# Deeper software pipeline for the attention-pooling kernel: six-slot input ring, layer 2 split into steps over two periods, single-buffered first activation, re-timed softmax and output stages

A Trainium2 kernel in raw Bass, reviewed for correctness before it was run.

## The reference

~~~python
import numpy as np
import jax
import jax.numpy as jnp
def _softmax(x, axis=-1):
    return jax.nn.softmax(x, axis=axis)
def _gelu(x):
    return jax.nn.gelu(x, approximate=True)
def _silu(x):
    return jax.nn.silu(x)
def _sigmoid(x):
    return jax.nn.sigmoid(x)
def _layernorm(x, axis=-1, eps=1e-05):
    m = jnp.mean(x, axis=axis, keepdims=True)
    v = jnp.var(x, axis=axis, keepdims=True)
    return (x - m) / jnp.sqrt(v + eps)
def _scatter_add(tgt, idx, src, axis=0):
    return tgt.at[idx].add(src)
def _segment_sum(src, seg, n):
    return jax.ops.segment_sum(src, seg, n)
kernel_name = 'mk_rec_standalone_d1_rec_r8_a3606c'
def setup_inputs(seed: int=0):
    np.random.seed(seed)
    _w = jnp.asarray
    def _rec_inputs():
        import jax
        import jax.numpy as jnp
        _rk = jax.random.key(seed)
        r_queries = -0.00154741 + 1.00114 * jax.random.normal(jax.random.fold_in(_rk, 1), (2048, 128), jnp.float32)
        r_user_behaviors = -0.00010897 + 0.999902 * jax.random.normal(jax.random.fold_in(_rk, 2), (2048, 200, 128), jnp.float32)
        r_masks = jax.random.randint(jax.random.fold_in(_rk, 3), (2048, 200), 0, 2, jnp.int32)
        return (r_queries, r_user_behaviors, r_masks)
    r_queries, r_user_behaviors, r_masks = _rec_inputs()
    def _L0_rec_setup():
        import jax, jax.numpy as jnp
        import numpy as np
        NEG_LARGE = -2.0 ** 32 + 1.0
        key = jax.random.key(seed)
        ks = jax.random.split(key, 8)
        B, L, D = (256, 200, 64)
        H1, H2 = (80, 40)
        queries = jax.random.normal(ks[0], (B, 2 * D), dtype=jnp.float32)
        user_behaviors = jax.random.normal(ks[1], (B, L, 2 * D), dtype=jnp.float32)
        masks = jax.random.randint(ks[2], (B, L), 0, 2, dtype=jnp.int32)
        s = 1.0 / np.sqrt(8 * D)
        w1 = jax.random.uniform(ks[3], (8 * D, H1), minval=-s, maxval=s, dtype=jnp.float32)
        b1 = jnp.zeros((H1,), jnp.float32)
        s2 = 1.0 / np.sqrt(H1)
        w2 = jax.random.uniform(ks[4], (H1, H2), minval=-s2, maxval=s2, dtype=jnp.float32)
        b2 = jnp.zeros((H2,), jnp.float32)
        s3 = 1.0 / np.sqrt(H2)
        w3 = jax.random.uniform(ks[5], (H2, 1), minval=-s3, maxval=s3, dtype=jnp.float32)
        b3 = jnp.zeros((1,), jnp.float32)
        return {'queries': queries, 'user_behaviors': user_behaviors, 'masks': masks, 'w1': w1, 'b1': b1, 'w2': w2, 'b2': b2, 'w3': w3, 'b3': b3}
    _L0_rec_all = _L0_rec_setup()
    _L0_rec_in = {k: v for k, v in _L0_rec_all.items() if k in ('w1', 'b1', 'w2', 'b2', 'w3', 'b3')}
    del _L0_rec_all
    return {'r_queries': r_queries, 'r_user_behaviors': r_user_behaviors, 'r_masks': r_masks, 'L0_rec_w1': _L0_rec_in['w1'], 'L0_rec_b1': _L0_rec_in['b1'], 'L0_rec_w2': _L0_rec_in['w2'], 'L0_rec_b2': _L0_rec_in['b2'], 'L0_rec_w3': _L0_rec_in['w3'], 'L0_rec_b3': _L0_rec_in['b3']}
def reference(r_queries, r_user_behaviors, r_masks, L0_rec_w1, L0_rec_b1, L0_rec_w2, L0_rec_b2, L0_rec_w3, L0_rec_b3):
    import jax
    import jax.numpy as jnp
    def _L0_rec_ref(queries, user_behaviors, masks, w1, b1, w2, b2, w3, b3):
        import jax, jax.numpy as jnp
        import numpy as np
        NEG_LARGE = -2.0 ** 32 + 1.0
        B, L, twoD = user_behaviors.shape
        q = jnp.broadcast_to(queries[:, None, :], (B, L, twoD))
        feats = jnp.concatenate([q, user_behaviors, q - user_behaviors, q * user_behaviors], axis=-1)
        h = jax.nn.sigmoid(jnp.einsum('blf,fh->blh', feats, w1) + b1)
        h = jax.nn.sigmoid(jnp.einsum('blh,hk->blk', h, w2) + b2)
        scores = jnp.einsum('blk,ko->blo', h, w3) + b3
        valid = (masks != 0)[:, :, None]
        scores = jnp.where(valid, scores, NEG_LARGE)
        attn = jax.nn.softmax(scores, axis=1)
        return jnp.sum(attn * user_behaviors, axis=1)
    y = _L0_rec_ref(r_queries, r_user_behaviors, r_masks, L0_rec_w1, L0_rec_b1, L0_rec_w2, L0_rec_b2, L0_rec_w3, L0_rec_b3)
    return y
_drawn_inputs = setup_inputs
def setup_inputs(seed=0):
    import zlib
    import numpy as np
    out = dict(_drawn_inputs(seed))
    spreads = {'L0_rec_b1': (0.0, 0.8), 'L0_rec_b2': (0.0, 0.8)}
    factors = {'r_queries': 7.184, 'L0_rec_w1': 3.929, 'L0_rec_w2': 3.992, 'L0_rec_w3': 4.194}
    for name, (base, spread) in spreads.items():
        noise = np.random.default_rng([zlib.crc32(name.encode()), seed]).standard_normal(out[name].shape)
        drawn = base * np.exp(spread * noise) if base else spread * noise
        out[name] = jnp.asarray(drawn.astype(out[name].dtype))
    for name, factor in factors.items():
        out[name] = (out[name] * factor).astype(out[name].dtype)
    return out
~~~

## The kernel before

This version passed the check below.

~~~python
import concourse.bass as bass
from concourse import mybir
from contextlib import ExitStack
USERS, L, D = 2048, 200, 128
H1, H2 = 80, 40
G = 16
S = 128 // G
R = L // S
GROUPS = USERS // G
UNROLL = 4
TURNS = GROUPS // UNROLL
DEPTH = 3
GC = G * L
NEG_LARGE = -2.0 ** 32
TB = 4
T_CHUNKS = [(a, min(a + TB, R)) for a in range(0, R, TB)]
NT = len(T_CHUNKS)
PAIRS = G // 2
QUARTERS = 4
QU = G // QUARTERS
L2_CHUNKS = [(0, 9), (9, 17), (17, 25)]
N2 = len(L2_CHUNKS)
COLT = 4
W2_TOP = 13
L2_AT = [(2, 1), (2, 2), (2, 3)]
PROD_AT = (2, 4)
L3_AT = (2, 5)
PMAX_AT = (3, 0)
NEG_MAX_AT = (3, 1)
EXP_AT = (3, 1)
F_AT = (3, 2)
ACC_AT = (3, 3)
SUM_AT = (3, 4)
OUT_AT = (3, 5)
C_IDENT, C_BLOCK, C_SEL, C_AUG2, C_AUG3, C_END = 0, 128, 144, 160, 160 + 81, 160 + 81 + 41
def pooling_program(nc, x, qT, masks, w1, b1, w2, b2, w3, b3, consts, out):
    fp32, fp16, int32 = mybir.dt.float32, mybir.dt.float16, mybir.dt.int32
    ALU, ACT, AX = mybir.AluOpType, mybir.ActivationFunctionType, mybir.AxisListType
    x_v = x.rearrange("(g u) (s r) d -> g (u s) (r d)", u=G, s=S)
    out_v = out.rearrange("(g u) d -> g u d", u=G)
    def reached(g, n):
        return not isinstance(g, int) or g >= n
    def live(g):
        return not isinstance(g, int) or 0 <= g < GROUPS
    def due(p, at, j):
        return j == at[1] and live(p - at[0])
    def periods(eng, period):
        for k in range(UNROLL):
            period(k, k)
        with eng.Fori(1, TURNS) as i:
            for k in range(UNROLL):
                period(i * UNROLL + k, k)
        for k in range(DEPTH):
            period(GROUPS + k, k)
    with ExitStack() as ctx:
        def sb(name, shape, dt=fp32):
            return ctx.enter_context(nc.sbuf_tensor(name, shape, dt))
        def sem(name):
            return ctx.enter_context(nc.semaphore(name))
        con = sb("con", [128, C_END])
        ident = con[:, C_IDENT:C_IDENT + 128]
        block16 = con[:, C_BLOCK:C_BLOCK + G]
        sel = con[:, C_SEL:C_SEL + G]
        aug2 = con[0:H1 + 1, C_AUG2:C_AUG2 + H1 + 1]
        aug3 = con[0:H2 + 1, C_AUG3:C_AUG3 + H2 + 1]
        q_all = sb("q_all", [128, USERS])
        w1_sb = sb("w1_sb", [128, 4, H1])
        w_qac = sb("w_qac", [128, H1])
        w_xbc = sb("w_xbc", [128, H1])
        b1_sb = sb("b1_sb", [H1, 1])
        w2_in = sb("w2_in", [H1 + 1, H2])
        w2_f = sb("w2_f", [H1 + 1, H2])
        w2_parts = sb("w2_parts", [H1 + 1, 2, H2], fp16)
        w2_top = sb("w2_top", [128, 4])
        w2_scale = sb("w2_scale", [128, 2])
        w3_in = sb("w3_in", [H2 + 1, 1])
        w3_wide = sb("w3_wide", [H2 + 1, 128])
        w3_b = sb("w3_b", [128, H2 + 1])
        bias_all = sb("bias_all", [H1, USERS])
        valid_i = sb("valid_i", [128, GROUPS * R], int32)
        valid_all = valid_i[:, :].bitcast(fp32)
        minus_one = sb("minus_one", [1, 1])
        one_row = sb("one_row", [1, 128])
        xs = sb("xs", [128, UNROLL, R, D])
        xT = sb("xT", [128, 2, G, R, S])
        wb = sb("wb", [128, 2, G, H1])
        bias = sb("bias", [H1, 2, G])
        t1 = sb("t1", [H1, 2, R, G, S])
        t1_hi = sb("t1_hi", [128, 2, R, G, S], fp16)
        t1_lo = sb("t1_lo", [H1, 2, R, G, S], fp16)
        t2 = sb("t2", [128, 2, R, H2])
        prod = sb("prod", [128, R, H2])
        score = sb("score", [128, 3, R])
        pen = sb("pen", [128, R])
        pmax = sb("pmax", [128, 1])
        umax = sb("umax", [1, G])
        umax_wide = sb("umax_wide", [1, G, S])
        neg_max = sb("neg_max", [128, 1])
        e = sb("e", [128, R])
        e_sum = sb("e_sum", [128, 1])
        e_block = sb("e_block", [128, R, G])
        acc_sb = sb("acc_sb", [128, D])
        recip = sb("recip", [G, 1])
        out_sb = sb("out_sb", [G, UNROLL, D])
        bank = [ctx.enter_context(nc.psum_tensor(f"bank{i}", [128, 512], fp32)) for i in range(8)]
        xT_ps, z1_ps, z2_ps, acc_ps, misc_ps = bank[0:2], bank[2:4], bank[4:6], bank[6], bank[7]
        pmaxT_ps = misc_ps[0:1, 0:128]
        neg_max_ps = misc_ps[:, 128:129]
        den_ps = misc_ps[0:G, 132:133]
        sum_ps = misc_ps[0:G, 256:256 + D]
        in_con, in_q, in_w1, in_small, in_mask = (sem(n) for n in ("in_con", "in_q", "in_w1", "in_small", "in_mask"))
        filled = sem("filled")
        w1_mixed = sem("w1_mixed")
        bias_mm = sem("bias_mm")
        bias_set = sem("bias_set")
        w3_widened = sem("w3_widened")
        w23_mm = sem("w23_mm")
        w2_row_top = sem("w2_row_top")
        w2_topT = sem("w2_topT")
        w2_top_one = sem("w2_top_one")
        w2_top_mm = sem("w2_top_mm")
        w2_step = sem("w2_step")
        w2_ready = sem("w2_ready")
        w3_ready = sem("w3_ready")
        mask_ready = sem("mask_ready")
        x_in = [sem(f"x_in{k}") for k in range(UNROLL)]
        xT_mm = sem("xT_mm")
        xT_out_a = sem("xT_out_a")
        xT_out_v = sem("xT_out_v")
        wb_mul = sem("wb_mul")
        wb_ready = sem("wb_ready")
        bias_ready = sem("bias_ready")
        z1_mm = sem("z1_mm")
        t1_done = sem("t1_done")
        hi_done = sem("hi_done")
        lo_pool = sem("lo_pool")
        lo_dve = sem("lo_dve")
        z2_mm = sem("z2_mm")
        t2_done = sem("t2_done")
        prod_done = sem("prod_done")
        sum_done = sem("sum_done")
        pen_done = sem("pen_done")
        valid_done = sem("valid_done")
        score_done = sem("score_done")
        pmax_done = sem("pmax_done")
        pmaxT_mm = sem("pmaxT_mm")
        umax_done = sem("umax_done")
        umax_wide_done = sem("umax_wide_done")
        neg_max_mm = sem("neg_max_mm")
        neg_max_done = sem("neg_max_done")
        e_done = sem("e_done")
        e_block_done = sem("e_block_done")
        final_mm = sem("final_mm")
        acc_done = sem("acc_done")
        sum_mm = sem("sum_mm")
        recip_done = sem("recip_done")
        out_done = sem("out_done")
        stored = [sem(f"stored{k}") for k in range(UNROLL)]
        DVE_T = (1, 2, 3)
        ACT_T = tuple(j for j in range(NT) if j not in DVE_T)
        POOL_Q = (0, 1, 2)
        DVE_Q = (3,)
        NA, NV = len(ACT_T), len(DVE_T)
        def wait_xT_chunk(eng, g, j):
            if j in ACT_T:
                eng.wait_ge(xT_out_a, g * NA + ACT_T.index(j) + 1)
            else:
                eng.wait_ge(xT_out_v, g * NV + DVE_T.index(j) + 1)
        block = ctx.enter_context(nc.Block())
        @block.sync
        def _(sp):
            sp.dma_start(con[:, :], consts).then_inc(in_con, 16)
            sp.dma_start(w1_sb[:, :, :], w1.rearrange("(c p) h -> p c h", p=128)).then_inc(in_w1, 16)
            sp.dma_start(xs[:, 0, :, :].rearrange("p r d -> p (r d)"), x_v[0, :, :]).then_inc(x_in[0], 16)
            sp.dma_start(q_all[:, :], qT).then_inc(in_q, 16)
            sp.dma_start(b1_sb[:, :], b1.rearrange("(h a) -> h a", a=1)).then_inc(in_small, 16)
            sp.dma_start(w2_in[0:H1, :], w2).then_inc(in_small, 16)
            sp.dma_start(w2_in[H1:H1 + 1, :], b2.rearrange("(a h) -> a h", a=1)).then_inc(in_small, 16)
            sp.dma_start(w3_in[0:H2, :], w3).then_inc(in_small, 16)
            sp.dma_start(w3_in[H2:H2 + 1, :], b3.rearrange("(a h) -> a h", a=1)).then_inc(in_small, 16)
            for k in range(1, UNROLL):
                sp.dma_start(xs[:, k, :, :].rearrange("p r d -> p (r d)"), x_v[k, :, :]).then_inc(x_in[k], 16)
                if k == 1:
                    sp.dma_start(valid_i[:, :], masks).then_inc(in_mask, 16)
            with sp.Fori(1, TURNS) as i:
                for k in range(UNROLL):
                    g = i * UNROLL + k
                    sp.wait_ge(final_mm, g - UNROLL + 1)
                    sp.dma_start(xs[:, k, :, :].rearrange("p r d -> p (r d)"),
                                 x_v[bass.ds(g, 1), :, :].rearrange("a p n -> p (a n)")).then_inc(x_in[k], 16)
                    sp.wait_ge(out_done, g - UNROLL + 1)
                    sp.dma_start(out_v[bass.ds(g - UNROLL, 1), :, :].rearrange("a u d -> u (a d)"),
                                 out_sb[:, k, :]).then_inc(stored[k], 16)
            for k in range(UNROLL):
                sp.wait_ge(out_done, GROUPS - UNROLL + k + 1)
                sp.dma_start(out_v[GROUPS - UNROLL + k, :, :], out_sb[:, k, :]).then_inc(stored[k], 16)
            for k in range(UNROLL):
                sp.wait_ge(stored[k], 16 * TURNS)
        @block.gpsimd
        def _(pool):
            pool.wait_ge(in_w1, 16)
            pool.wait_ge(in_q, 16)
            pool.wait_ge(w1_mixed, 2)
            def period(p, k):
                if live(p):
                    if reached(p, 2):
                        pool.wait_ge(z1_mm, (p - 1) * PAIRS)
                    q_g = q_all[:, bass.ds(p * G, G)]
                    nc.gpsimd.tensor_tensor(wb[:, k % 2, :, :],
                                            w1_sb[:, 3, :].rearrange("p (a h) -> p a h", a=1).broadcast_to([128, G, H1]),
                                            q_g.rearrange("p (u a) -> p u a", a=1).broadcast_to([128, G, H1]),
                                            ALU.mult).then_inc(wb_mul, 1)
                    pool.wait_ge(wb_mul, p + 1)
                    nc.gpsimd.tensor_tensor(wb[:, k % 2, :, :], wb[:, k % 2, :, :],
                                            w_xbc[:, :].rearrange("p (a h) -> p a h", a=1).broadcast_to([128, G, H1]),
                                            ALU.add).then_inc(wb_ready, 1)
                    if reached(p, 2):
                        pool.wait_ge(t1_done, (p - 1) * PAIRS)
                    if isinstance(p, int) and p == 0:
                        pool.wait_ge(bias_set, USERS // 512)
                    nc.gpsimd.tensor_copy(bias[:, k % 2, :], bias_all[:, bass.ds(p * G, G)]).then_inc(bias_ready, 1)
                g, b = p - 1, (k - 1) % 2
                if live(g):
                    for n, m in enumerate(POOL_Q):
                        pool.wait_ge(hi_done, g * QUARTERS + m + 1)
                        if n == 0 and reached(g, 2):
                            pool.wait_ge(z2_mm, (g - 1) * N2)
                        us = slice(m * QU, (m + 1) * QU)
                        nc.gpsimd.tensor_tensor(t1_lo[:, b, :, us, :], t1[:, b, :, us, :], t1_hi[0:H1, b, :, us, :],
                                                ALU.subtract).then_inc(lo_pool, 1)
            periods(pool, period)
        @block.scalar
        def _(act):
            act.wait_ge(w2_step, 4)
            def period(p, k):
                g1, k1 = p - 1, (k - 1) % UNROLL
                g2, k2 = p - 2, (k - 2) % UNROLL
                g3 = p - 3
                for j in range(PAIRS):
                    if due(p, EXP_AT, j):
                        act.wait_ge(neg_max_mm, g3 + 1)
                        nc.scalar.copy(neg_max[:, :], neg_max_ps).then_inc(neg_max_done, 1)
                        act.wait_ge(neg_max_done, g3 + 1)
                        act.wait_ge(score_done, g3 + 1)
                        if reached(g3, 1):
                            act.wait_ge(e_block_done, g3)
                            act.wait_ge(final_mm, g3)
                        nc.scalar.activation(e[:, :], score[:, 2, :], ACT.Exp, bias=neg_max[:, :],
                                             accum_out=e_sum[:, :]).then_inc(e_done, 1)
                    if live(p) and j - 1 in ACT_T:
                        c = j - 1
                        a, z = T_CHUNKS[c]
                        act.wait_ge(xT_mm, p * NT + c + 1)
                        if c == ACT_T[0] and reached(p, 2):
                            act.wait_ge(z1_mm, (p - 1) * PAIRS)
                        nc.scalar.copy(xT[:, k % 2, :, a:z, :].rearrange("d u r s -> d r u s"),
                                       xT_ps[(NT * k + c) % 2][:, 0:(z - a) * 128]
                                       .rearrange("d (r u s) -> d r u s", u=G, s=S)).then_inc(xT_out_a, 1)
                    if live(g1):
                        act.wait_ge(z1_mm, g1 * PAIRS + j + 1)
                        if j == 0:
                            act.wait_ge(bias_ready, g1 + 1)
                            if reached(g1, 2):
                                act.wait_ge(lo_pool, (g1 - 1) * len(POOL_Q))
                                act.wait_ge(lo_dve, (g1 - 1) * len(DVE_Q))
                        for n in range(2):
                            u = 2 * j + n
                            last = nc.scalar.activation(
                                t1[:, k1 % 2, :, u, :],
                                z1_ps[j % 2][0:H1, n * L:(n + 1) * L].rearrange("h (r s) -> h r s", s=S),
                                ACT.Tanh, bias=bias[:, k1 % 2, u:u + 1], scale=0.5)
                        last.then_inc(t1_done, 1)
                    for c, (a, z) in enumerate(L2_CHUNKS):
                        if due(p, L2_AT[c], j):
                            act.wait_ge(z2_mm, g2 * N2 + c + 1)
                            if c == 0 and reached(g2, 2):
                                act.wait_ge(prod_done, g2 - 1)
                            nc.scalar.activation(t2[:, k2 % 2, a:z, :].rearrange("p r h -> p (r h)"),
                                                 z2_ps[(N2 * k2 + c) % 2][:, 0:(z - a) * H2],
                                                 ACT.Tanh, scale=w2_scale[:, 1:2]).then_inc(t2_done, 1)
            periods(act, period)
        @block.vector
        def _(dve):
            nc.vector.memset(t1_hi[64:96, :, :, :, :], 1.0).then_inc(filled, 1)
            nc.vector.memset(acc_ps[:, :], 0.0).then_inc(filled, 1)
            nc.vector.memset(minus_one[:, :], -1.0).then_inc(filled, 1)
            nc.vector.memset(one_row[:, :], 1.0).then_inc(filled, 1)
            nc.vector.memset(w2_top[:, :], 0.0).then_inc(filled, 1)
            dve.wait_ge(in_w1, 16)
            nc.vector.tensor_tensor(w_qac[:, :], w1_sb[:, 0, :], w1_sb[:, 2, :], ALU.add).then_inc(w1_mixed, 1)
            nc.vector.tensor_tensor(w_xbc[:, :], w1_sb[:, 1, :], w1_sb[:, 2, :], ALU.subtract).then_inc(w1_mixed, 1)
            dve.wait_ge(in_small, 80)
            nc.vector.tensor_copy(w3_wide[:, :], w3_in[:, :].broadcast_to([H2 + 1, 128])).then_inc(w3_widened, 1)
            for n in range(USERS // 512):
                dve.wait_ge(bias_mm, n + 1)
                nc.vector.tensor_scalar(bias_all[:, n * 512:(n + 1) * 512], z1_ps[n % 2][0:H1, :],
                                        b1_sb[:, :], 0.5, ALU.add, ALU.mult).then_inc(bias_set, 1)
            dve.wait_ge(w23_mm, 2)
            nc.vector.tensor_copy(w3_b[:, :], z2_ps[1][:, 0:H2 + 1]).then_inc(w3_ready, 1)
            w2_ps = z2_ps[0][0:H1 + 1, 0:H2]
            dve.wait_ge(filled, 5)
            nc.vector.tensor_reduce(w2_top[0:H1 + 1, 0:1], w2_ps, AX.X, ALU.max,
                                    apply_absolute_value=True).then_inc(w2_row_top, 1)
            dve.wait_ge(w2_topT, 1)
            nc.vector.tensor_reduce(w2_top[0:1, 1:2], misc_ps[0:1, 0:128], AX.X, ALU.max).then_inc(w2_top_one, 1)
            dve.wait_ge(w2_top_mm, 1)
            nc.vector.tensor_scalar(w2_top[:, 2:3], misc_ps[:, 128:129], 2.0 ** -90, None, ALU.max).then_inc(w2_step, 1)
            dve.wait_ge(w2_step, 1)
            top_bits, top_exp = w2_top[:, 2:3].bitcast(int32), w2_top[:, 3:4].bitcast(int32)
            nc.vector.tensor_scalar(top_exp, top_bits, 0x7F800000, None, ALU.bitwise_and).then_inc(w2_step, 1)
            dve.wait_ge(w2_step, 2)
            scale, inverse = w2_scale[:, 0:1].bitcast(int32), w2_scale[:, 1:2].bitcast(int32)
            nc.vector.tensor_scalar(scale, top_exp, -1.0, float((2 * 127 + W2_TOP) << 23),
                                    ALU.mult, ALU.add).then_inc(w2_step, 1)
            dve.wait_ge(w2_step, 3)
            nc.vector.tensor_scalar(inverse, scale, -1.0, float((2 * 127 - 1) << 23),
                                    ALU.mult, ALU.add).then_inc(w2_step, 1)
            nc.vector.tensor_scalar(w2_f[:, :], w2_ps, w2_scale[0:H1 + 1, 0:1], None, ALU.mult).then_inc(w2_step, 1)
            dve.wait_ge(w2_step, 5)
            nc.vector.tensor_copy(w2_parts[:, 0, :], w2_f[:, :]).then_inc(w2_step, 1)
            dve.wait_ge(w2_step, 6)
            nc.vector.tensor_tensor(w2_parts[:, 1, :], w2_f[:, :], w2_parts[:, 0, :], ALU.subtract).then_inc(w2_ready, 1)
            dve.wait_ge(in_mask, 16)
            nc.vector.tensor_scalar(valid_all, valid_i[:, :], 0, None, ALU.not_equal).then_inc(mask_ready, 1)
            def period(p, k):
                g1, b1_ = p - 1, (k - 1) % 2
                g2, k2 = p - 2, (k - 2) % UNROLL
                g3, k3 = p - 3, (k - 3) % UNROLL
                for j in range(PAIRS):
                    if due(p, PMAX_AT, j):
                        dve.wait_ge(pmaxT_mm, g3 + 1)
                        nc.vector.tensor_reduce(umax[:, :], pmaxT_ps.rearrange("a (u s) -> a u s", s=S),
                                                AX.X, ALU.max).then_inc(umax_done, 1)
                        dve.wait_ge(umax_done, g3 + 1)
                        if reached(g3, 1):
                            dve.wait_ge(neg_max_mm, g3)
                        nc.vector.tensor_copy(umax_wide[:, :, :],
                                              umax[:, :].rearrange("a (u b) -> a u b", b=1).broadcast_to([1, G, S])
                                              ).then_inc(umax_wide_done, 1)
                    if live(p) and j - 1 in DVE_T:
                        c = j - 1
                        a, z = T_CHUNKS[c]
                        dve.wait_ge(xT_mm, p * NT + c + 1)
                        if c == DVE_T[0] and reached(p, 2):
                            dve.wait_ge(z1_mm, (p - 1) * PAIRS)
                        nc.vector.tensor_copy(xT[:, k % 2, :, a:z, :].rearrange("d u r s -> d r u s"),
                                              xT_ps[(NT * k + c) % 2][:, 0:(z - a) * 128]
                                              .rearrange("d (r u s) -> d r u s", u=G, s=S)).then_inc(xT_out_v, 1)
                    if due(p, EXP_AT, j):
                        dve.wait_ge(e_done, g3 + 1)
                        if reached(g3, 1):
                            dve.wait_ge(final_mm, g3)
                        nc.vector.tensor_tensor(
                            e_block[:, :, :],
                            e[:, :].rearrange("p (r a) -> p r a", a=1).broadcast_to([128, R, G]),
                            block16.rearrange("p (a u) -> p a u", a=1).broadcast_to([128, R, G]),
                            ALU.mult).then_inc(e_block_done, 1)
                    if due(p, ACC_AT, j):
                        dve.wait_ge(final_mm, g3 + 1)
                        if reached(g3, 1):
                            dve.wait_ge(sum_mm, g3)
                        nc.vector.tensor_copy(acc_sb[:, :], acc_ps[:, 0:D]).then_inc(acc_done, 1)
                    if due(p, OUT_AT, j):
                        dve.wait_ge(sum_mm, g3 + 1)
                        nc.vector.reciprocal(recip[:, :], den_ps).then_inc(recip_done, 1)
                        dve.wait_ge(recip_done, g3 + 1)
                        if reached(g3, UNROLL):
                            dve.wait_ge(stored[k3], (g3 - k3) * (16 // UNROLL))
                        nc.vector.tensor_scalar(out_sb[:, k3, :], sum_ps, recip[:, :], None,
                                                ALU.mult).then_inc(out_done, 1)
                    if live(g1) and j % 2 == 1:
                        m = j // 2
                        us = slice(m * QU, (m + 1) * QU)
                        dve.wait_ge(t1_done, g1 * PAIRS + j + 1)
                        if m == 0 and reached(g1, 2):
                            dve.wait_ge(z2_mm, (g1 - 1) * N2)
                        nc.vector.tensor_copy(t1_hi[0:H1, b1_, :, us, :], t1[:, b1_, :, us, :]).then_inc(hi_done, 1)
                        if m in DVE_Q:
                            dve.wait_ge(hi_done, g1 * QUARTERS + m + 1)
                            nc.vector.tensor_tensor(t1_lo[:, b1_, :, us, :], t1[:, b1_, :, us, :],
                                                    t1_hi[0:H1, b1_, :, us, :], ALU.subtract).then_inc(lo_dve, 1)
                    if due(p, PROD_AT, j):
                        dve.wait_ge(t2_done, (g2 + 1) * N2)
                        nc.vector.tensor_tensor(
                            prod[:, :, :], t2[:, k2 % 2, :, :],
                            w3_b[:, 0:H2].rearrange("p (a h) -> p a h", a=1).broadcast_to([128, R, H2]),
                            ALU.mult).then_inc(prod_done, 1)
                    if due(p, L3_AT, j):
                        valid_g = valid_all[:, bass.ds(g2 * R, R)]
                        nc.vector.tensor_scalar(pen[:, :], valid_g, -NEG_LARGE, NEG_LARGE,
                                                ALU.mult, ALU.add).then_inc(pen_done, 1)
                        dve.wait_ge(prod_done, g2 + 1)
                        nc.vector.tensor_reduce(score[:, 0, :], prod[:, :, :], AX.X, ALU.add).then_inc(sum_done, 1)
                        dve.wait_ge(sum_done, g2 + 1)
                        nc.vector.scalar_tensor_tensor(score[:, 1, :], score[:, 0, :], w3_b[:, H2:H2 + 1],
                                                       valid_g, ALU.add, ALU.mult).then_inc(valid_done, 1)
                        dve.wait_ge(valid_done, g2 + 1)
                        dve.wait_ge(pen_done, g2 + 1)
                        if reached(g2, 1):
                            dve.wait_ge(e_done, g2)
                        nc.vector.tensor_tensor(score[:, 2, :], score[:, 1, :], pen[:, :],
                                                ALU.add).then_inc(score_done, 1)
                        dve.wait_ge(score_done, g2 + 1)
                        if reached(g2, 1):
                            dve.wait_ge(pmaxT_mm, g2)
                        nc.vector.tensor_reduce(pmax[:, :], score[:, 2, :], AX.X, ALU.max).then_inc(pmax_done, 1)
            periods(dve, period)
        @block.tensor
        def _(pe):
            pe.wait_ge(in_con, 16)
            pe.wait_ge(filled, 5)
            pe.wait_ge(in_q, 16)
            pe.wait_ge(w1_mixed, 2)
            for n in range(USERS // 512):
                if n >= 2:
                    pe.wait_ge(bias_set, n - 1)
                nc.tensor.matmul(z1_ps[n % 2][0:H1, :], w_qac[:, :], q_all[:, n * 512:(n + 1) * 512],
                                 start=True, stop=True).then_inc(bias_mm, 1)
            pe.wait_ge(in_small, 80)
            nc.tensor.matmul(z2_ps[0][0:H1 + 1, 0:H2], aug2, w2_in[:, :], start=True, stop=True).then_inc(w23_mm, 1)
            pe.wait_ge(w3_widened, 1)
            nc.tensor.matmul(z2_ps[1][:, 0:H2 + 1], w3_wide[:, :], aug3, start=True, stop=True).then_inc(w23_mm, 1)
            pe.wait_ge(w2_row_top, 1)
            nc.tensor.transpose(misc_ps[0:1, 0:128], w2_top[:, 0:1], ident).then_inc(w2_topT, 1)
            pe.wait_ge(w2_top_one, 1)
            nc.tensor.matmul(misc_ps[:, 128:129], one_row[:, :], w2_top[0:1, 1:2], start=True, stop=True).then_inc(w2_top_mm, 1)
            pe.wait_ge(bias_set, USERS // 512)
            pe.wait_ge(w3_ready, 1)
            pe.wait_ge(w2_ready, 1)
            def period(p, k):
                g1, k1 = p - 1, (k - 1) % UNROLL
                g2, k2 = p - 2, (k - 2) % UNROLL
                g3, k3 = p - 3, (k - 3) % UNROLL
                for j in range(PAIRS):
                    if due(p, PMAX_AT, j):
                        pe.wait_ge(pmax_done, g3 + 1)
                        if reached(g3, 1):
                            pe.wait_ge(out_done, g3)
                        nc.tensor.transpose(pmaxT_ps, pmax[:, :], ident).then_inc(pmaxT_mm, 1)
                    if due(p, NEG_MAX_AT, j):
                        pe.wait_ge(umax_wide_done, g3 + 1)
                        nc.tensor.matmul(neg_max_ps, umax_wide[:, :, :].rearrange("a u s -> a (u s)"),
                                         minus_one[:, :], start=True, stop=True).then_inc(neg_max_mm, 1)
                    if live(p) and j >= 1:
                        c = j - 1
                        a, z = T_CHUNKS[c]
                        if c == 0:
                            pe.wait_ge(x_in[k], (p - k) * (16 // UNROLL) + 16)
                        if c >= 2:
                            wait_xT_chunk(pe, p, c - 2)
                        elif reached(p, 1):
                            wait_xT_chunk(pe, p - 1, NT + c - 2)
                        for r in range(a, z):
                            last = nc.tensor.transpose(xT_ps[(NT * k + c) % 2][:, (r - a) * 128:(r - a + 1) * 128],
                                                       xs[:, k, r, :], ident)
                        last.then_inc(xT_mm, 1)
                    if live(g1):
                        if j == 0:
                            pe.wait_ge(wb_ready, g1 + 1)
                            pe.wait_ge(xT_out_a, (g1 + 1) * NA)
                            pe.wait_ge(xT_out_v, (g1 + 1) * NV)
                        if j >= 2:
                            pe.wait_ge(t1_done, g1 * PAIRS + j - 1)
                        elif reached(g1, 1):
                            pe.wait_ge(t1_done, g1 * PAIRS + j - 1)
                        for n in range(2):
                            u = 2 * j + n
                            last = nc.tensor.matmul(z1_ps[j % 2][0:H1, n * L:(n + 1) * L], wb[:, k1 % 2, u, :],
                                                    xT[:, k1 % 2, u, :, :].rearrange("d r s -> d (r s)"),
                                                    start=True, stop=True)
                        last.then_inc(z1_mm, 1)
                    for c, (a, z) in enumerate(L2_CHUNKS):
                        if due(p, L2_AT[c], j):
                            if c == 0:
                                pe.wait_ge(lo_pool, (g2 + 1) * len(POOL_Q))
                                pe.wait_ge(lo_dve, (g2 + 1) * len(DVE_Q))
                            if c >= 2 or reached(g2, 1):
                                pe.wait_ge(t2_done, g2 * N2 + c - 1)
                            for r in range(a, z):
                                to = z2_ps[(N2 * k2 + c) % 2][:, (r - a) * H2:(r - a + 1) * H2]
                                hi = t1_hi[0:H1 + 1, k2 % 2, r, :, :].rearrange("h u s -> h (u s)")
                                lo = t1_lo[:, k2 % 2, r, :, :].rearrange("h u s -> h (u s)")
                                nc.tensor.matmul(to, hi, w2_parts[:, 0, :], start=True, stop=False)
                                nc.tensor.matmul(to, hi, w2_parts[:, 1, :], start=False, stop=False)
                                last = nc.tensor.matmul(to, lo, w2_parts[0:H1, 0, :], start=False, stop=True)
                            last.then_inc(z2_mm, 1)
                    if due(p, F_AT, j):
                        pe.wait_ge(e_block_done, g3 + 1)
                        nc.tensor.matmul(den_ps, block16, e_sum[:, :], start=True, stop=True)
                        for r in range(R):
                            c = r % COLT
                            last = nc.tensor.matmul(acc_ps[32 * c:32 * c + G, 0:D], e_block[:, r, :], xs[:, k3, r, :],
                                                    start=(r < COLT), stop=(r >= R - COLT))
                        last.then_inc(final_mm, 1)
                    if due(p, SUM_AT, j):
                        pe.wait_ge(acc_done, g3 + 1)
                        nc.tensor.matmul(sum_ps, sel, acc_sb[:, :], start=True, stop=True).then_inc(sum_mm, 1)
            periods(pe, period)
_ORDER = ["r_user_behaviors", "qT", "masks", "L0_rec_w1", "L0_rec_b1", "L0_rec_w2", "L0_rec_b2",
          "L0_rec_w3", "L0_rec_b3", "consts"]
def kernel(**inputs):
    import numpy as np
    import concourse.bacc as bacc
    from concourse import mybir as m
    from concourse.bass_utils import run_bass_kernel_spmd
    consts = np.zeros((128, C_END), np.float32)
    consts[:, C_IDENT:C_IDENT + 128] = np.eye(128)
    for p in range(128):
        consts[p, C_BLOCK + p // S] = 1.0
        if p % 32 < G:
            consts[p, C_SEL + p % 32] = 1.0
    for at, n in ((C_AUG2, H1), (C_AUG3, H2)):
        for j in range(n):
            consts[j, at + j] = 0.5
            consts[j, at + n] = 0.5
        consts[n, at + n] = 1.0
    given = dict(inputs)
    given["qT"] = np.asarray(inputs["r_queries"]).T
    given["masks"] = np.asarray(inputs["r_masks"]).reshape(GROUPS, G * S, R).transpose(1, 0, 2).reshape(G * S, GROUPS * R)
    given["consts"] = consts
    nc = bacc.Bacc("TRN2", target_bir_lowering=False, num_devices=1)
    arrays, args = {}, []
    for name in _ORDER:
        a = np.ascontiguousarray(given[name])
        arrays[f"in_{name}"] = a
        args.append(nc.dram_tensor(f"in_{name}", a.shape, m.dt.from_np(a.dtype), kind="ExternalInput").ap())
    out = nc.dram_tensor("out_0", (USERS, D), m.dt.float32, kind="ExternalOutput").ap()
    pooling_program(nc, *args, out)
    r = run_bass_kernel_spmd(nc, [arrays], core_ids=[0])
    return r.results[0]["out_0"]
~~~

## The change

The change deepens the ring of user-behaviour tiles and output tiles from four slots to six, and spreads each group's work over five periods instead of four. Layer 2 is cut into seven matmul steps, and its tanh, product and reduction are done chunk by chunk, so that no engine waits long inside one period. The SBUF this needs comes from keeping `t1` in one buffer, guarded quarter by quarter. Since 128 groups are not a multiple of six, the last two groups and the drain are unrolled after the loop, and slot semaphores are counted by turn number.

~~~diff
--- before.py
+++ after.py
@@ -6,11 +6,11 @@
 G = 16
 S = 128 // G
 R = L // S
 GROUPS = USERS // G
-UNROLL = 4
+UNROLL = 6
 TURNS = GROUPS // UNROLL
-DEPTH = 3
+DEPTH = 4
 GC = G * L
 NEG_LARGE = -2.0 ** 32
 TB = 4
 T_CHUNKS = [(a, min(a + TB, R)) for a in range(0, R, TB)]
@@ -21,18 +21,20 @@
 L2_CHUNKS = [(0, 9), (9, 17), (17, 25)]
 N2 = len(L2_CHUNKS)
 COLT = 4
 W2_TOP = 13
-L2_AT = [(2, 1), (2, 2), (2, 3)]
-PROD_AT = (2, 4)
-L3_AT = (2, 5)
-PMAX_AT = (3, 0)
-NEG_MAX_AT = (3, 1)
-EXP_AT = (3, 1)
-F_AT = (3, 2)
-ACC_AT = (3, 3)
-SUM_AT = (3, 4)
-OUT_AT = (3, 5)
+L2_STEPS = [(0, 0, 3, (2, 2)), (0, 3, 6, (2, 3)), (0, 6, 9, (2, 4)), (1, 9, 13, (2, 5)),
+            (1, 13, 17, (2, 6)), (2, 17, 21, (2, 7)), (2, 21, 25, (3, 0))]
+T2_AT = [(2, 4), (2, 6), (3, 0)]
+L3_AT = [(2, 5), (2, 7), (3, 1)]
+SCORE_AT = (3, 2)
+PMAX_AT = (3, 3)
+NEG_MAX_AT = (3, 4)
+EXP_AT = (3, 5)
+F_AT = (3, 6)
+ACC_AT = (3, 7)
+SUM_AT = (4, 0)
+OUT_AT = (4, 1)
 C_IDENT, C_BLOCK, C_SEL, C_AUG2, C_AUG3, C_END = 0, 128, 144, 160, 160 + 81, 160 + 81 + 41
 def pooling_program(nc, x, qT, masks, w1, b1, w2, b2, w3, b3, consts, out):
     fp32, fp16, int32 = mybir.dt.float32, mybir.dt.float16, mybir.dt.int32
     ALU, ACT, AX = mybir.AluOpType, mybir.ActivationFunctionType, mybir.AxisListType
@@ -45,14 +47,16 @@
     def due(p, at, j):
         return j == at[1] and live(p - at[0])
     def periods(eng, period):
         for k in range(UNROLL):
-            period(k, k)
+            period(k, k, 0)
         with eng.Fori(1, TURNS) as i:
             for k in range(UNROLL):
-                period(i * UNROLL + k, k)
-        for k in range(DEPTH):
-            period(GROUPS + k, k)
+                period(i * UNROLL + k, k, i)
+        for p in range(TURNS * UNROLL, GROUPS + DEPTH):
+            period(p, p % UNROLL, p // UNROLL)
+    def lagging(p, k, t, lag):
+        return p - lag, (k - lag) % UNROLL, t - 1 if k < lag else t
     with ExitStack() as ctx:
         def sb(name, shape, dt=fp32):
             return ctx.enter_context(nc.sbuf_tensor(name, shape, dt))
         def sem(name):
@@ -84,13 +88,13 @@
         xs = sb("xs", [128, UNROLL, R, D])
         xT = sb("xT", [128, 2, G, R, S])
         wb = sb("wb", [128, 2, G, H1])
         bias = sb("bias", [H1, 2, G])
-        t1 = sb("t1", [H1, 2, R, G, S])
+        t1 = sb("t1", [H1, R, G, S])
         t1_hi = sb("t1_hi", [128, 2, R, G, S], fp16)
         t1_lo = sb("t1_lo", [H1, 2, R, G, S], fp16)
         t2 = sb("t2", [128, 2, R, H2])
-        prod = sb("prod", [128, R, H2])
+        prod = sb("prod", [128, 2, R, H2])
         score = sb("score", [128, 3, R])
         pen = sb("pen", [128, R])
         pmax = sb("pmax", [128, 1])
         umax = sb("umax", [1, G])
@@ -155,9 +159,9 @@
         sum_mm = sem("sum_mm")
         recip_done = sem("recip_done")
         out_done = sem("out_done")
         stored = [sem(f"stored{k}") for k in range(UNROLL)]
-        DVE_T = (1, 2, 3)
+        DVE_T = (0, 2, 4)
         ACT_T = tuple(j for j in range(NT) if j not in DVE_T)
         POOL_Q = (0, 1, 2)
         DVE_Q = (3,)
         NA, NV = len(ACT_T), len(DVE_T)
@@ -165,8 +169,13 @@
             if j in ACT_T:
                 eng.wait_ge(xT_out_a, g * NA + ACT_T.index(j) + 1)
             else:
                 eng.wait_ge(xT_out_v, g * NV + DVE_T.index(j) + 1)
+        def wait_lo(eng, g, m):
+            if m in POOL_Q:
+                eng.wait_ge(lo_pool, g * len(POOL_Q) + POOL_Q.index(m) + 1)
+            else:
+                eng.wait_ge(lo_dve, g * len(DVE_Q) + DVE_Q.index(m) + 1)
         block = ctx.enter_context(nc.Block())
         @block.sync
         def _(sp):
             sp.dma_start(con[:, :], consts).then_inc(in_con, 16)
@@ -177,32 +186,39 @@
             sp.dma_start(w2_in[0:H1, :], w2).then_inc(in_small, 16)
             sp.dma_start(w2_in[H1:H1 + 1, :], b2.rearrange("(a h) -> a h", a=1)).then_inc(in_small, 16)
             sp.dma_start(w3_in[0:H2, :], w3).then_inc(in_small, 16)
             sp.dma_start(w3_in[H2:H2 + 1, :], b3.rearrange("(a h) -> a h", a=1)).then_inc(in_small, 16)
-            for k in range(1, UNROLL):
-                sp.dma_start(xs[:, k, :, :].rearrange("p r d -> p (r d)"), x_v[k, :, :]).then_inc(x_in[k], 16)
+            for k in range(UNROLL):
+                if k >= 1:
+                    sp.dma_start(xs[:, k, :, :].rearrange("p r d -> p (r d)"), x_v[k, :, :]).then_inc(x_in[k], 16)
                 if k == 1:
                     sp.dma_start(valid_i[:, :], masks).then_inc(in_mask, 16)
+                sp.sem_inc(stored[k], 16)
+            def load(g, k):
+                sp.wait_ge(final_mm, g - UNROLL + 1)
+                sp.dma_start(xs[:, k, :, :].rearrange("p r d -> p (r d)"),
+                             x_v[bass.ds(g, 1), :, :].rearrange("a p n -> p (a n)")).then_inc(x_in[k], 16)
+            def store(g, k):
+                sp.wait_ge(out_done, g + 1)
+                sp.dma_start(out_v[bass.ds(g, 1), :, :].rearrange("a u d -> u (a d)"),
+                             out_sb[:, k, :]).then_inc(stored[k], 16)
             with sp.Fori(1, TURNS) as i:
                 for k in range(UNROLL):
-                    g = i * UNROLL + k
-                    sp.wait_ge(final_mm, g - UNROLL + 1)
-                    sp.dma_start(xs[:, k, :, :].rearrange("p r d -> p (r d)"),
-                                 x_v[bass.ds(g, 1), :, :].rearrange("a p n -> p (a n)")).then_inc(x_in[k], 16)
-                    sp.wait_ge(out_done, g - UNROLL + 1)
-                    sp.dma_start(out_v[bass.ds(g - UNROLL, 1), :, :].rearrange("a u d -> u (a d)"),
-                                 out_sb[:, k, :]).then_inc(stored[k], 16)
+                    load(i * UNROLL + k, k)
+                    store(i * UNROLL + k - UNROLL, k)
+            for g in range(TURNS * UNROLL, GROUPS):
+                load(g, g % UNROLL)
+                store(g - UNROLL, g % UNROLL)
+            for g in range(GROUPS - UNROLL, GROUPS):
+                store(g, g % UNROLL)
             for k in range(UNROLL):
-                sp.wait_ge(out_done, GROUPS - UNROLL + k + 1)
-                sp.dma_start(out_v[GROUPS - UNROLL + k, :, :], out_sb[:, k, :]).then_inc(stored[k], 16)
-            for k in range(UNROLL):
-                sp.wait_ge(stored[k], 16 * TURNS)
+                sp.wait_ge(stored[k], 16 * (1 + len(range(k, GROUPS, UNROLL))))
         @block.gpsimd
         def _(pool):
             pool.wait_ge(in_w1, 16)
             pool.wait_ge(in_q, 16)
             pool.wait_ge(w1_mixed, 2)
-            def period(p, k):
+            def period(p, k, t):
                 if live(p):
                     if reached(p, 2):
                         pool.wait_ge(z1_mm, (p - 1) * PAIRS)
                     q_g = q_all[:, bass.ds(p * G, G)]
@@ -225,17 +241,16 @@
                         pool.wait_ge(hi_done, g * QUARTERS + m + 1)
                         if n == 0 and reached(g, 2):
                             pool.wait_ge(z2_mm, (g - 1) * N2)
                         us = slice(m * QU, (m + 1) * QU)
-                        nc.gpsimd.tensor_tensor(t1_lo[:, b, :, us, :], t1[:, b, :, us, :], t1_hi[0:H1, b, :, us, :],
+                        nc.gpsimd.tensor_tensor(t1_lo[:, b, :, us, :], t1[:, :, us, :], t1_hi[0:H1, b, :, us, :],
                                                 ALU.subtract).then_inc(lo_pool, 1)
             periods(pool, period)
         @block.scalar
         def _(act):
             act.wait_ge(w2_step, 4)
-            def period(p, k):
-                g1, k1 = p - 1, (k - 1) % UNROLL
-                g2, k2 = p - 2, (k - 2) % UNROLL
+            def period(p, k, t):
+                g1 = p - 1
                 g3 = p - 3
                 for j in range(PAIRS):
                     if due(p, EXP_AT, j):
                         act.wait_ge(neg_max_mm, g3 + 1)
@@ -259,23 +274,23 @@
                     if live(g1):
                         act.wait_ge(z1_mm, g1 * PAIRS + j + 1)
                         if j == 0:
                             act.wait_ge(bias_ready, g1 + 1)
-                            if reached(g1, 2):
-                                act.wait_ge(lo_pool, (g1 - 1) * len(POOL_Q))
-                                act.wait_ge(lo_dve, (g1 - 1) * len(DVE_Q))
+                        if j % 2 == 0 and reached(g1, 1):
+                            wait_lo(act, g1 - 1, j // 2)
                         for n in range(2):
                             u = 2 * j + n
                             last = nc.scalar.activation(
-                                t1[:, k1 % 2, :, u, :],
+                                t1[:, :, u, :],
                                 z1_ps[j % 2][0:H1, n * L:(n + 1) * L].rearrange("h (r s) -> h r s", s=S),
-                                ACT.Tanh, bias=bias[:, k1 % 2, u:u + 1], scale=0.5)
+                                ACT.Tanh, bias=bias[:, (k - 1) % 2, u:u + 1], scale=0.5)
                         last.then_inc(t1_done, 1)
                     for c, (a, z) in enumerate(L2_CHUNKS):
-                        if due(p, L2_AT[c], j):
-                            act.wait_ge(z2_mm, g2 * N2 + c + 1)
-                            if c == 0 and reached(g2, 2):
-                                act.wait_ge(prod_done, g2 - 1)
+                        if due(p, T2_AT[c], j):
+                            g, k2, _ = lagging(p, k, t, T2_AT[c][0])
+                            act.wait_ge(z2_mm, g * N2 + c + 1)
+                            if reached(g, 2):
+                                act.wait_ge(prod_done, (g - 2) * N2 + c + 1)
                             nc.scalar.activation(t2[:, k2 % 2, a:z, :].rearrange("p r h -> p (r h)"),
                                                  z2_ps[(N2 * k2 + c) % 2][:, 0:(z - a) * H2],
                                                  ACT.Tanh, scale=w2_scale[:, 1:2]).then_inc(t2_done, 1)
             periods(act, period)
@@ -321,12 +336,11 @@
             dve.wait_ge(w2_step, 6)
             nc.vector.tensor_tensor(w2_parts[:, 1, :], w2_f[:, :], w2_parts[:, 0, :], ALU.subtract).then_inc(w2_ready, 1)
             dve.wait_ge(in_mask, 16)
             nc.vector.tensor_scalar(valid_all, valid_i[:, :], 0, None, ALU.not_equal).then_inc(mask_ready, 1)
-            def period(p, k):
+            def period(p, k, t):
                 g1, b1_ = p - 1, (k - 1) % 2
-                g2, k2 = p - 2, (k - 2) % UNROLL
-                g3, k3 = p - 3, (k - 3) % UNROLL
+                g3 = p - 3
                 for j in range(PAIRS):
                     if due(p, PMAX_AT, j):
                         dve.wait_ge(pmaxT_mm, g3 + 1)
                         nc.vector.tensor_reduce(umax[:, :], pmaxT_ps.rearrange("a (u s) -> a u s", s=S),
@@ -360,50 +374,55 @@
                         if reached(g3, 1):
                             dve.wait_ge(sum_mm, g3)
                         nc.vector.tensor_copy(acc_sb[:, :], acc_ps[:, 0:D]).then_inc(acc_done, 1)
                     if due(p, OUT_AT, j):
-                        dve.wait_ge(sum_mm, g3 + 1)
+                        g, ko, used = lagging(p, k, t, OUT_AT[0])
+                        dve.wait_ge(sum_mm, g + 1)
                         nc.vector.reciprocal(recip[:, :], den_ps).then_inc(recip_done, 1)
-                        dve.wait_ge(recip_done, g3 + 1)
-                        if reached(g3, UNROLL):
-                            dve.wait_ge(stored[k3], (g3 - k3) * (16 // UNROLL))
-                        nc.vector.tensor_scalar(out_sb[:, k3, :], sum_ps, recip[:, :], None,
+                        dve.wait_ge(recip_done, g + 1)
+                        dve.wait_ge(stored[ko], used * 16 + 16)
+                        nc.vector.tensor_scalar(out_sb[:, ko, :], sum_ps, recip[:, :], None,
                                                 ALU.mult).then_inc(out_done, 1)
                     if live(g1) and j % 2 == 1:
                         m = j // 2
                         us = slice(m * QU, (m + 1) * QU)
                         dve.wait_ge(t1_done, g1 * PAIRS + j + 1)
                         if m == 0 and reached(g1, 2):
                             dve.wait_ge(z2_mm, (g1 - 1) * N2)
-                        nc.vector.tensor_copy(t1_hi[0:H1, b1_, :, us, :], t1[:, b1_, :, us, :]).then_inc(hi_done, 1)
+                        nc.vector.tensor_copy(t1_hi[0:H1, b1_, :, us, :], t1[:, :, us, :]).then_inc(hi_done, 1)
                         if m in DVE_Q:
                             dve.wait_ge(hi_done, g1 * QUARTERS + m + 1)
-                            nc.vector.tensor_tensor(t1_lo[:, b1_, :, us, :], t1[:, b1_, :, us, :],
+                            nc.vector.tensor_tensor(t1_lo[:, b1_, :, us, :], t1[:, :, us, :],
                                                     t1_hi[0:H1, b1_, :, us, :], ALU.subtract).then_inc(lo_dve, 1)
-                    if due(p, PROD_AT, j):
-                        dve.wait_ge(t2_done, (g2 + 1) * N2)
-                        nc.vector.tensor_tensor(
-                            prod[:, :, :], t2[:, k2 % 2, :, :],
-                            w3_b[:, 0:H2].rearrange("p (a h) -> p a h", a=1).broadcast_to([128, R, H2]),
-                            ALU.mult).then_inc(prod_done, 1)
-                    if due(p, L3_AT, j):
-                        valid_g = valid_all[:, bass.ds(g2 * R, R)]
+                    for c, (a, z) in enumerate(L2_CHUNKS):
+                        if due(p, L3_AT[c], j):
+                            g, k2, _ = lagging(p, k, t, L3_AT[c][0])
+                            dve.wait_ge(t2_done, g * N2 + c + 1)
+                            nc.vector.tensor_tensor(
+                                prod[:, k2 % 2, a:z, :], t2[:, k2 % 2, a:z, :],
+                                w3_b[:, 0:H2].rearrange("p (a h) -> p a h", a=1).broadcast_to([128, z - a, H2]),
+                                ALU.mult).then_inc(prod_done, 1)
+                            dve.wait_ge(prod_done, g * N2 + c + 1)
+                            if c == 0 and reached(g, 1):
+                                dve.wait_ge(valid_done, g)
+                            nc.vector.tensor_reduce(score[:, 0, a:z], prod[:, k2 % 2, a:z, :], AX.X,
+                                                    ALU.add).then_inc(sum_done, 1)
+                    if due(p, SCORE_AT, j):
+                        valid_g = valid_all[:, bass.ds(g3 * R, R)]
                         nc.vector.tensor_scalar(pen[:, :], valid_g, -NEG_LARGE, NEG_LARGE,
                                                 ALU.mult, ALU.add).then_inc(pen_done, 1)
-                        dve.wait_ge(prod_done, g2 + 1)
-                        nc.vector.tensor_reduce(score[:, 0, :], prod[:, :, :], AX.X, ALU.add).then_inc(sum_done, 1)
-                        dve.wait_ge(sum_done, g2 + 1)
+                        dve.wait_ge(sum_done, (g3 + 1) * N2)
                         nc.vector.scalar_tensor_tensor(score[:, 1, :], score[:, 0, :], w3_b[:, H2:H2 + 1],
                                                        valid_g, ALU.add, ALU.mult).then_inc(valid_done, 1)
-                        dve.wait_ge(valid_done, g2 + 1)
-                        dve.wait_ge(pen_done, g2 + 1)
-                        if reached(g2, 1):
-                            dve.wait_ge(e_done, g2)
+                        dve.wait_ge(valid_done, g3 + 1)
+                        dve.wait_ge(pen_done, g3 + 1)
+                        if reached(g3, 1):
+                            dve.wait_ge(e_done, g3)
                         nc.vector.tensor_tensor(score[:, 2, :], score[:, 1, :], pen[:, :],
                                                 ALU.add).then_inc(score_done, 1)
-                        dve.wait_ge(score_done, g2 + 1)
-                        if reached(g2, 1):
-                            dve.wait_ge(pmaxT_mm, g2)
+                        dve.wait_ge(score_done, g3 + 1)
+                        if reached(g3, 1):
+                            dve.wait_ge(pmaxT_mm, g3)
                         nc.vector.tensor_reduce(pmax[:, :], score[:, 2, :], AX.X, ALU.max).then_inc(pmax_done, 1)
             periods(dve, period)
         @block.tensor
         def _(pe):
@@ -426,12 +445,11 @@
             nc.tensor.matmul(misc_ps[:, 128:129], one_row[:, :], w2_top[0:1, 1:2], start=True, stop=True).then_inc(w2_top_mm, 1)
             pe.wait_ge(bias_set, USERS // 512)
             pe.wait_ge(w3_ready, 1)
             pe.wait_ge(w2_ready, 1)
-            def period(p, k):
-                g1, k1 = p - 1, (k - 1) % UNROLL
-                g2, k2 = p - 2, (k - 2) % UNROLL
-                g3, k3 = p - 3, (k - 3) % UNROLL
+            def period(p, k, t):
+                g1, k1, _ = lagging(p, k, t, 1)
+                g3, k3, _ = lagging(p, k, t, 3)
                 for j in range(PAIRS):
                     if due(p, PMAX_AT, j):
                         pe.wait_ge(pmax_done, g3 + 1)
                         if reached(g3, 1):
@@ -444,9 +462,9 @@
                     if live(p) and j >= 1:
                         c = j - 1
                         a, z = T_CHUNKS[c]
                         if c == 0:
-                            pe.wait_ge(x_in[k], (p - k) * (16 // UNROLL) + 16)
+                            pe.wait_ge(x_in[k], t * 16 + 16)
                         if c >= 2:
                             wait_xT_chunk(pe, p, c - 2)
                         elif reached(p, 1):
                             wait_xT_chunk(pe, p - 1, NT + c - 2)
@@ -468,23 +486,26 @@
                             last = nc.tensor.matmul(z1_ps[j % 2][0:H1, n * L:(n + 1) * L], wb[:, k1 % 2, u, :],
                                                     xT[:, k1 % 2, u, :, :].rearrange("d r s -> d (r s)"),
                                                     start=True, stop=True)
                         last.then_inc(z1_mm, 1)
-                    for c, (a, z) in enumerate(L2_CHUNKS):
-                        if due(p, L2_AT[c], j):
-                            if c == 0:
-                                pe.wait_ge(lo_pool, (g2 + 1) * len(POOL_Q))
-                                pe.wait_ge(lo_dve, (g2 + 1) * len(DVE_Q))
-                            if c >= 2 or reached(g2, 1):
-                                pe.wait_ge(t2_done, g2 * N2 + c - 1)
+                    for c, a, z, at in L2_STEPS:
+                        if due(p, at, j):
+                            g, k2, _ = lagging(p, k, t, at[0])
+                            first, end = L2_CHUNKS[c]
+                            if a == 0:
+                                pe.wait_ge(lo_pool, (g + 1) * len(POOL_Q))
+                                pe.wait_ge(lo_dve, (g + 1) * len(DVE_Q))
+                            if a == first and (c >= 2 or reached(g, 1)):
+                                pe.wait_ge(t2_done, g * N2 + c - 1)
                             for r in range(a, z):
-                                to = z2_ps[(N2 * k2 + c) % 2][:, (r - a) * H2:(r - a + 1) * H2]
+                                to = z2_ps[(N2 * k2 + c) % 2][:, (r - first) * H2:(r - first + 1) * H2]
                                 hi = t1_hi[0:H1 + 1, k2 % 2, r, :, :].rearrange("h u s -> h (u s)")
                                 lo = t1_lo[:, k2 % 2, r, :, :].rearrange("h u s -> h (u s)")
                                 nc.tensor.matmul(to, hi, w2_parts[:, 0, :], start=True, stop=False)
                                 nc.tensor.matmul(to, hi, w2_parts[:, 1, :], start=False, stop=False)
                                 last = nc.tensor.matmul(to, lo, w2_parts[0:H1, 0, :], start=False, stop=True)
-                            last.then_inc(z2_mm, 1)
+                            if z == end:
+                                last.then_inc(z2_mm, 1)
                     if due(p, F_AT, j):
                         pe.wait_ge(e_block_done, g3 + 1)
                         nc.tensor.matmul(den_ps, block16, e_sum[:, :], start=True, stop=True)
                         for r in range(R):
@@ -492,9 +513,9 @@
                             last = nc.tensor.matmul(acc_ps[32 * c:32 * c + G, 0:D], e_block[:, r, :], xs[:, k3, r, :],
                                                     start=(r < COLT), stop=(r >= R - COLT))
                         last.then_inc(final_mm, 1)
                     if due(p, SUM_AT, j):
-                        pe.wait_ge(acc_done, g3 + 1)
+                        pe.wait_ge(acc_done, p - SUM_AT[0] + 1)
                         nc.tensor.matmul(sum_ps, sel, acc_sb[:, :], start=True, stop=True).then_inc(sum_mm, 1)
             periods(pe, period)
 _ORDER = ["r_user_behaviors", "qT", "masks", "L0_rec_w1", "L0_rec_b1", "L0_rec_w2", "L0_rec_b2",
           "L0_rec_w3", "L0_rec_b3", "consts"]
~~~

## The check

The check is the build for the chip, then a run in the instruction-level simulator with its race detector on. The run must end, and the outputs must be finite and agree with the reference within bounds. The ways it can end:

A. it passes
B. a data race: two accesses to the same memory (SBUF, PSUM or DRAM) that nothing orders, a PSUM bank conflict among them
C. a semaphore race: a wait that different increments can meet, or an increment or clear that is not ordered with a wait and can change what the wait sees
D. deadlock or hang: instructions wait on each other for ever, whether the build finds the cycle, the simulator stops, or the run times out
E. NaN or inf turns up in an output or on the way
F. wrong values: finite, but they differ from the reference by more than the check allows
G. a read of memory that was never written or still holds another tile's data, or an access out of bounds
H. the build refuses the kernel: no space, an operand or instruction that the hardware rules do not allow, or a check of the builder such as low-precision accumulation
I. the chip stops the program with an error

## The review, before the run

**Trip counts.** `TURNS` is 21 and the loop runs i = 1..20, so periods 0–5, 6–125 and 126–131 are each emitted once. The latest stage is `OUT_AT = (4, 1)`, so group 127 ends in period 131. SP stores 0–119 in the loop, then 120 and 121, then 122–127. `lagging` subtracts a turn exactly when `k < lag`. Six is even, so every `% 2` index still follows the group's parity.

**`stored`.** `sp.sem_inc(stored[k], 16)` pre-pays one round. DVE waits `used * 16 + 16`, which is the pre-payment plus all earlier stores of that slot. The next DMA increment comes only after that wait, through `out_done`. The final totals are 368 for slots 0 and 1 and 352 for the others, matching 22 and 21 stores.

**`xs`.** `load` waits `final_mm` for group g-6, and PE waits `t * 16 + 16`, one DMA per turn. Load g+1 sits behind store g-6, whose `out_done` arrives in period g-2, well before period g+1 needs the load.

**`t1`, now single.** ACT rewrites a quarter only after `wait_lo(act, g1 - 1, j // 2)`. Pool's `lo` runs after `hi_done`, so both readers have finished. Quarter 3 uses `lo_dve`, which follows its own `hi_done` wait. These increments come from period p-1, so there is no cycle.

**`t1_hi`, `t1_lo`.** z2 of group g now ends at (3, 0). The next writers of that half wait `z2_mm >= (g1 - 1) * N2`, which PE reaches in the same period at j = 0. DVE first needs it at j = 1. PE needs nothing from those writers at that point.

**z2 banks.** Sequence number 3g+c selects the bank. The first step of each chunk waits `t2_done >= g * N2 + c - 1`, which covers the read two chunks back. The offset uses `r - first`, so split steps continue in the same bank. Every r closes its own three-matmul accumulation before the next `start=True`. By the Trainium skill's PSUM page that start clears written-bits and not data, so finished columns survive.

**`t2`, `prod`, `score`.** ACT waits `prod_done` for the same chunk two groups back. Chunks finish in order 0, 1, 2 per group on PE, ACT and DVE, so the counts are monotonic. `score[:, 0]` is rewritten from period g+3, j = 5, after `valid_done`; it was read at j = 2. `sum_done` is exactly 3(g3+1) at `SCORE_AT`.

**Bank 7.** In period p the order is SUM(p-4) at j = 0, OUT at j = 1, pmax transpose at j = 3, neg_max at j = 4, the ACT read at j = 5, and den at j = 6. The transpose waits `out_done >= g3`. neg_max waits `umax_wide_done`. den waits `e_block_done`, which follows the ACT copy. den therefore survives until OUT in the next period, and nothing overlaps.

**Bank 6, `acc_sb`.** SUM waits `acc_done` before the next F. ACC waits `sum_mm` for the previous group.

**xT chunks.** `DVE_T = (0, 2, 4)` leaves ACT 1, 3, 5 and 6. PE's wait on chunk c-2 still resolves. The first chunk of each copier (0 and 1) carries the `z1_mm` wait for reuse.

**Deadlock.** Within one j, ACT depends on PE, and DVE depends on PE and ACT. PE depends only on earlier j: pmax from j = 2, umax from j = 3, e_block from j = 5, t1 from j-2. Pool's `lo` for group p-1 feeds ACT only in period p+1. The graph is well founded.

**Space.** `xs` takes 76,800 bytes per partition, `xT` 25,600, `t1`, `t1_hi`, `t1_lo` and `valid_i` 12,800 each, and `t2` and `prod` 8,000 each. The total is about 207,380 bytes against about 212,800 usable (about 208 KiB on the Trainium skill's SBUF page). A second `t1` half would not have fitted. Semaphores number 62.

**Numerics and uninitialised reads.** The arithmetic is the same per element. Each buffer's first read follows a counted write, and the `t1_hi` ones row is still set in both halves.

**Least trust.** The SBUF margin is only about 5.4 KB, and `stored` mixes a sequencer increment with DMA increments. Both close on the counts above.

A 0.85, B 0.04, C 0.03, D 0.03, E 0.005, F 0.01, G 0.01, H 0.02, I 0.005

Forecast: A

## The result

The version passed the check.

## Why

The result covers the build, one simulated run that ended, the race detector, and outputs within bounds. Why it holds is read from the code; none of the slips below was run.

**Slot counts with six slots.** PE waits `pe.wait_ge(x_in[k], t * 16 + 16)`, and each slot gets one 16-count load per turn. A slot's next load waits `final_mm` for the group that used it, so no later load can fill the count. The tail loads 126 and 127 bring slots 0 and 1 to 22 loads, or 352, and t = 21 asks for 352. The old factor `(16 // UNROLL)` would now be 2. At t = 1 it would ask for 28 instead of 32, and at t = 4 for 64 instead of 80. PE could then read a slot whose load was unfinished or not begun.

**`stored`.** `sp.sem_inc(stored[k], 16)` makes the first use's wait equal 16, so one expression serves every turn. The store of the current turn waits `out_done`, which DVE raises only after its wait on `stored`. No increment can therefore stand in for a missing one.

**Single `t1`.** Before ACT rewrites a quarter it runs `wait_lo(act, g1 - 1, j // 2)`. That `lo` subtraction comes after `hi_done`, so both readers are finished. The old wait, `(g1 - 1) * len(POOL_Q)`, reaches only group g1-2. Kept with one buffer, it would have left some of group g1-1's readers, Pool's subtraction of quarter 0 for one, unordered against the overwrite.

**Layer 2 in steps.** A chunk's first step waits `t2_done` up to the chunk that last used its bank. Columns count from `first`, not `a`, and `z2_mm` rises only `if z == end`. With `r - a`, a second step would overwrite the first step's columns. With an increment per step, ACT's count of three per group would be met too early.

**`prod`.** It has two halves, both written and read by DVE. Before group g+2 writes a half in period g+4, the score stage of period g+3 has run `dve.wait_ge(sum_done, (g3 + 1) * N2)`. Group g's reads are finished by then.

**Bank 7 and the output stage.** Group p-4's output stage runs in period p at j = 1. The transpose at j = 3 waits for an `out_done` count of g3, which takes in group p-4, so `den_ps` and `sum_ps` have been read. If the output stage had kept `g3 + 1` for `sum_mm`, DVE at j = 1 of period p would wait for PE's sum at j = 0 of period p+1. That sum waits `acc_done` from DVE at j = 7 of period p, later in DVE's own order, which is a deadlock.

**Space.** The tensors add up to 207,380 bytes per partition. A second `t1` half would bring 220,180, above the limit of about 212,800.

The evidence does not settle whether the change is faster, how far the outputs are from the bounds, or which waits could be dropped safely.

## On a chip

The Trainium skill's page on DMA bandwidth and descriptors says that a DMA's semaphore must be 0 at its first DMA use, while `sp.sem_inc(stored[k], 16)` puts each `stored` at 16 before its first store; the simulated run passed with this, and its effect on a chip is open. ScalarE's Tanh and Exp tables are generated to per-function error budgets, and nothing shown compares the simulator's values for them with a chip's, so the accuracy on a chip is open. Run time and the gain from the deeper pipeline are open too, since nothing shown is a chip run or a timing.

## The review in hindsight

The forecast was right. What decided it was counting with real numbers where six does not divide 128: "The final totals are 368 for slots 0 and 1 and 352 for the others, matching 22 and 21 stores." The other deciding step was placing every stage in a period and a j, which showed PE waiting on ACT and DVE for work of an earlier j or period and answered the deadlock question. The byte sum, including the remark that a second `t1` half would not fit, closed the question of space.

One gap is real. The paragraph headed "**`t2`, `prod`, `score`.**" quotes the wait on `prod_done`, which protects `t2` from being overwritten. It gives the `sum_done` count at `SCORE_AT` but does not tie it to `prod`, so it does not say what keeps DVE from rewriting a half of `prod` while an earlier reduction reads it. Nothing shown establishes that program order on one engine suffices there. That same wait does it: `dve.wait_ge(sum_done, (g3 + 1) * N2)` in the score stage, one period earlier. The conclusion stands, but that link was left unstated.

## What to carry to other kernels

When a ring changes length, recompute every wait that was scaled by the old length, and count first use, steady loop and tail apart, above all when the length no longer divides the trip count or 16. When a double buffer becomes single, each overwrite must wait for the readers of the immediately preceding group, so a wait that reached two groups back has to move up by one. When a stage moves to a later period, change the group index in all of its waits together, and place each producer and consumer in code order to see that none waits on something behind itself.
